# A change to a kernel

A Trainium2 kernel in raw Bass. Each change is traced through the code before it is run; then its result is given, and at the end why.

## The inputs

The reference program's inputs, by name, type and shape:

~~~text
x: float32 [100000, 128]
src: int32 [50000]
dst: int32 [50000]
edge_weight: float32 [50000]
L0_gnn_weight: float32 [128, 128]
L0_gnn_bias: float32 [128]
L1_gnn_W: float32 [8, 128, 128]
L1_gnn_b: float32 [8, 128]
L2_gnn_W_self: float32 [128, 128]
L2_gnn_b_self: float32 [128]
L2_gnn_W_nb: float32 [128, 128]
L2_gnn_b_nb: float32 [128]
L2_gnn_gamma: float32 [128]
L2_gnn_beta: float32 [128]
L3_gnn_W_self: float32 [128, 128]
L3_gnn_b_self: float32 [128]
L3_gnn_W_neigh: float32 [128, 128]
L3_gnn_b_neigh: float32 [128]
~~~

## The kernel

This version passes the check below. Parts that the changes do not touch are left out, as marked.

~~~python
from contextlib import ExitStack, contextmanager
import concourse.bass as bass
from concourse import mybir
F32 = mybir.dt.float32
I32 = mybir.dt.int32
BF16 = mybir.dt.bfloat16
F16 = mybir.dt.float16
ALU = mybir.AluOpType
ACT = mybir.ActivationFunctionType
AX = mybir.AxisListType
P = 128
D = 128
GROUP = 256
BLOCK = 512
PER = BLOCK // P
RING = 8
SLOTS = 4
BIG = 1.0e30
HALF_SCALE = 2048.0
# ... lines 20 to 25 stand in the diff
        self.NB = -(-(n_nodes + GROUP) // (BLOCK * SLOTS)) * SLOTS
        self.NP = self.NB * BLOCK
        self.NG = self.NP // GROUP
        self.NC = -(-n_edges // (P * RING)) * RING
        self.EP = self.NC * P
        self.KEY_PAD = self.NP - GROUP
        self.RB = self.NC // 4
        self.SP = 125
        self.SW = n_edges // self.SP
# ... lines 35 to 40 stand in the diff
    def __init__(self, nc, ctx, d):
        def sb(name, shape, dt):
            return ctx.enter_context(nc.sbuf_tensor(name, shape, dt))
        self.bank = [ctx.enter_context(nc.psum_tensor(f"bank{i}", [P, 512], F32)) for i in range(8)]
        self.iota_free = sb("iota_free", [P, 512], F32)
        self.iota_half = sb("iota_half", [P, 1024], F16)
        self.iota_part = sb("iota_part", [P, 1], F32)
        self.group_base = sb("group_base", [P, d.NG], F32)
        self.ident = sb("ident", [P, P], F32)
        self.before = sb("before", [P, P], F16)
# ... lines 51 to 56 left out
        self.key_dst = sb("key_dst", [P, d.NC], F32)
        self.ev = sb("ev", [P, d.NC], F32)
        self.row_src = sb("row_src", [P, d.NC], I32)
        self.row_dst = sb("row_dst", [P, d.NC], I32)
        self.w_in = sb("w_in", [P, d.NC], F32)
        self.w_alpha = sb("w_alpha", [P, d.NC], F32)
        self.w_mean = sb("w_mean", [P, d.NC], F32)
        self.w_gcn = sb("w_gcn", [P, d.NC], F32)
        self.records = sb("records", [P, d.NC, 4], F32)
        self.s_key = sb("s_key", [P, d.NC], F32)
        self.s_row = sb("s_row", [P, d.NC], I32)
        self.s_ev = sb("s_ev", [P, d.NC], F32)
# ... lines 69 to 74 stand in the diff
        self.w2n = sb("w2n", [P, D], F32)
        self.w3s = sb("w3s", [P, D], F32)
        self.w3n = sb("w3n", [P, D], F32)
# ... lines 78 to 84 left out
def semaphores(nc):
    taken = []
    def take(name):
        taken.append(nc.alloc_semaphore(name))
        return taken[-1]
    yield take
    nc.clear_and_free_semaphores(taken)
    nc.all_engine_barrier()
def chain(engine, semaphore):
    count = [0]
    def link(instruction):
        count[0] += 1
        instruction.then_inc(semaphore, 1)
        engine.wait_ge(semaphore, count[0])
    return link
# ... lines 100 to 109 left out
def phase_constants(nc, d, m):
    with ExitStack() as ctx:
        take = ctx.enter_context(semaphores(nc))
# ... lines 113 to 116 left out
        block = ctx.enter_context(nc.Block())
        @block.gpsimd
        def _(pool):
            nc.gpsimd.iota(iota_i[:], pattern=[[1, 1024]], base=0, channel_multiplier=0).then_inc(iotas, 1)
            nc.gpsimd.iota(part_i[:], pattern=[[0, 1]], base=0, channel_multiplier=1).then_inc(iotas, 1)
        @block.vector
        def _(dve):
            link = chain(dve, done)
            dve.wait_ge(iotas, 2)
            nc.vector.tensor_copy(m.iota_half[:], iota_i[:])
            nc.vector.tensor_copy(m.iota_part[:], part_i[:])
# ... lines 128 to 133 stand in the diff
            nc.vector.tensor_scalar(m.group_base[:], m.iota_free[:, 0:d.NG], float(GROUP), None, ALU.mult)
            nc.vector.tensor_scalar(m.ident[:], m.iota_free[:, 0:P], m.iota_part[:], None, ALU.is_equal)
            nc.vector.tensor_scalar(m.before[:], m.iota_free[:, 0:P], m.iota_part[:], None, ALU.is_gt)
def phase_weights(nc, d, m, a):
    with ExitStack() as ctx:
        take = ctx.enter_context(semaphores(nc))
        def sb(name, shape, dt):
            return ctx.enter_context(nc.sbuf_tensor(name, shape, dt))
# ... lines 142 to 151 left out
        step = take("weights_step")
        block = ctx.enter_context(nc.Block())
# ... lines 154 to 158 left out
        def _(sp):
            for tile, source in singles:
                sp.dma_start(tile[:], source).then_inc(loaded, 16)
            sp.dma_start(rel[:], a["L1_gnn_W"].rearrange("r i o -> i r o")).then_inc(loaded, 16)
            for k in range(3):
                sp.dma_start(rel_b[k:k + 1, :, :], a["L1_gnn_b"].unsqueeze(0)).then_inc(loaded, 16)
                for i, name in enumerate(biases):
                    sp.dma_start(bias[k:k + 1, i, :], a[name].unsqueeze(0)).then_inc(loaded, 16)
            sp.dma_start(m.gamma[:, 0, :], a["L2_gnn_gamma"].partition_broadcast(P)).then_inc(loaded, 16)
            sp.dma_start(m.beta[:, 0, :], a["L2_gnn_beta"].partition_broadcast(P)).then_inc(loaded, 16)
        @block.vector
        def _(dve):
# ... lines 171 to 197 left out
def phase_edges(nc, d, m, a):
    with ExitStack() as ctx:
        take = ctx.enter_context(semaphores(nc))
# ... lines 201 to 203 left out
        rows_f = [ctx.enter_context(nc.sbuf_tensor(f"rowsf_{n}", [P, 4, P], F32)) for n in names[:2]]
# ... lines 205 to 207 left out
        as_float = take("rows_as_float")
        turned = take("rows_turned")
        copied = take("rows_copied")
        masked = take("rows_masked")
        block = ctx.enter_context(nc.Block())
        pieces = rows_pieces(d)
        @block.sync
        def _(sp):
            sp.wait_ge(filled, 1)
            for n, tile in zip(names, rows):
                for k, p0, np_, e0, w in pieces:
                    sp.dma_start(tile[p0:p0 + np_, k, 0:w],
                                 a[n][e0:e0 + (np_ - 1) * P + w].rearrange("(p w) -> p w", w=w)).then_inc(loaded, 16)
        @block.vector
        def _(dve):
# ... lines 223 to 240 left out
        def _(pe):
            pe.wait_ge(as_float, 1)
            for i, tile in enumerate((rows_f[0], rows_f[1], rows[2])):
                for k in range(4):
                    last = nc.tensor.transpose(m.bank[i][:, k * d.RB:(k + 1) * d.RB], tile[0:d.RB, k, :],
                                               m.ident[0:d.RB, 0:d.RB])
            last.then_inc(turned, 1)
def phase_segments(nc, d, m, a, weights_dram):
    SP, SW = d.SP, d.SW
    with ExitStack() as ctx:
        take = ctx.enter_context(semaphores(nc))
        def sb(name, shape, dt=F32):
            return ctx.enter_context(nc.sbuf_tensor(name, shape, dt))
        def sem(name):
            return take(name)
        dst_i, prev_i, next_i = (sb(n, [SP, SW], I32) for n in ("sg_dst", "sg_prev", "sg_next"))
        ev = sb("sg_ev", [SP, SW])
        same_prev, same_next, ends = sb("same_prev", [SP, SW]), sb("same_next", [SP, SW]), sb("seg_ends", [SP, SW])
# ... lines 259 to 267 left out
        filled, loaded, step = sem("sg_filled"), sem("sg_loaded"), sem("sg_step")
        col_ready, row_done, row_ready, col_done = sem("sg_col_ready"), sem("sg_row_done"), sem("sg_row_ready"), sem("sg_col_done")
        shifted, expd, rooted, stored = sem("sg_shifted"), sem("sg_exp"), sem("sg_rooted"), sem("sg_stored")
        w_ready, reloaded, turned = sem("sg_w_ready"), sem("sg_reloaded"), sem("sg_turned")
        deg_ready = sem("sg_deg_ready")
        block = ctx.enter_context(nc.Block())
# ... lines 274 to 295 left out
        def _(dve):
# ... lines 297 to 313 left out
            def scan(k, out, data0, data1, op0, op1, row0, start, backwards):
# ... lines 315 to 319 left out
                first = 0 if backwards else 1
# ... lines 321 to 350 left out
        def _(act):
            act.wait_ge(shifted, 1)
            nc.scalar.activation(alpha[:], ex[:], ACT.Exp).then_inc(expd, 1)
            act.wait_ge(deg_ready, 1)
            nc.scalar.activation(rsq[:], work2[:], ACT.Sqrt).then_inc(rooted, 1)
        @block.tensor
        def _(pe):
# ... lines 358 to 372 left out
            last.then_inc(turned, 1)
def phase_histogram(nc, d, m, norm_dram, sorts):
    with ExitStack() as ctx:
        take = ctx.enter_context(semaphores(nc))
        def sb(name, shape, dt):
            return ctx.enter_context(nc.sbuf_tensor(name, shape, dt))
        def sem(name):
            return take(name)
# ... lines 381 to 387 left out
        incl = sb("incl", [P, 2, d.NG], F32)
        incl_i = sb("incl_i", [P, 2, d.NG], I32)
# ... lines 390 to 395 stand in the diff
        block = ctx.enter_context(nc.Block())
        def hist_ap(k):
            return hist[k // 4][0:d.TH, (k % 4) * P:(k % 4 + 1) * P]
        @block.vector
        def _(dve):
            link = chain(dve, step)
            with dve.Fori(0, d.NC // U) as i:
                for u in range(U):
# ... lines 404 to 409 left out
                    nc.vector.tensor_scalar(oh_dst[:, s, :], m.iota_half[:, 0:d.NG], sorts.dst_group[:, col], None, ALU.is_equal).then_inc(built, 1)
# ... lines 411 to 414 left out
            link(nc.vector.memset(zeros[:], 0.0))
            for k in range(2):
# ... lines 417 to 422 stand in the diff
            nc.vector.tensor_scalar(incl_i[:], incl_i[:], 7, None, ALU.arith_shift_right)
            nc.vector.tensor_scalar(start_i[:, 0, :], start_i[:, 0, :], 7, None, ALU.arith_shift_right)
# ... lines 425 to 432 left out
        def _(act):
            act.wait_ge(at_least_one, 1)
            nc.scalar.activation(deg_r[:], deg[:], ACT.Sqrt).then_inc(rooted, 1)
        @block.tensor
        def _(pe):
            pe.sem_inc(used, 2)
# ... lines 439 to 456 left out
        def _(sp):
            sp.wait_ge(table_ready, 1)
            sp.dma_start(norm_dram.rearrange("(k r l) o -> r k (l o)", k=d.KH, l=P), deg_r[:]).then_inc(stored, 16)
            sp.wait_ge(stored, 16)
class Sorts:
    def __init__(self, nc, ctx, d):
        def sb(name, shape, dt=F32):
            return ctx.enter_context(nc.sbuf_tensor(name, shape, dt))
# ... lines 465 to 470 left out
        self.cut = sb("cut_i", [P, 5, d.NC], I32)
def phase_digits(nc, d, m, s):
    with ExitStack() as ctx:
        take = ctx.enter_context(semaphores(nc))
        step = take("digits_step")
        block = ctx.enter_context(nc.Block())
        @block.vector
        def _(dve):
            link = chain(dve, step)
            for k, key in enumerate((m.key_src, m.key_src, m.key_src, m.key_dst)):
                last = nc.vector.tensor_copy(s.cut[:, k, :], key[:])
            link(last)
            nc.vector.tensor_scalar(s.cut[:, 0, :], s.cut[:, 0, :], 7, None, ALU.arith_shift_right)
            nc.vector.tensor_scalar(s.cut[:, 1, :], s.cut[:, 1, :], 127, None, ALU.bitwise_and)
            nc.vector.tensor_scalar(s.cut[:, 2, :], s.cut[:, 2, :], 8, None, ALU.arith_shift_right)
            link(nc.vector.tensor_scalar(s.cut[:, 3, :], s.cut[:, 3, :], 8, None, ALU.arith_shift_right))
            for k, out in enumerate((s.src_tile, s.src_node, s.src_group, s.dst_group)):
                nc.vector.tensor_copy(out[:], s.cut[:, k, :])
            nc.vector.tensor_copy(m.records[:, :, 0], m.row_dst[:])
            nc.vector.tensor_copy(m.records[:, :, 1], m.key_src[:])
            nc.vector.tensor_copy(m.records[:, :, 2], m.ev[:])
            nc.vector.tensor_copy(m.records[:, :, 3], m.ev[:])
def phase_rank(nc, d, m, s, norm_dram):
    with ExitStack() as ctx:
        take = ctx.enter_context(semaphores(nc))
        def sb(name, shape, dt):
            return ctx.enter_context(nc.sbuf_tensor(name, shape, dt))
        def sem(name):
            return take(name)
        one_hot = sb("rank_hot", [P, 4, d.NG], F16)
        unused = sb("rank_unused", [P, 4, d.NG], BF16)
        index = sb("norm_index", [P, RING], I32)
# ... lines 503 to 505 left out
        index_staged = sem("norm_index_staged")
        past_wait = sem("norm_past_wait")
        gathered = [sem(f"norm_gathered{u}") for u in range(RING)]
        counted, copied, step = sem("rank_counted"), sem("norm_copied"), sem("rank_step")
        block = ctx.enter_context(nc.Block())
        @block.vector
        def _(dve):
# ... lines 513 to 559 left out
        def _(pe):
            def chunk(c, slot):
                pe.wait_ge(hot_built, c + 1)
                wait_from(pe, counted, c)
                wait_from(pe, read, c - 3)
                nc.tensor.matmul(m.bank[slot][:, 0:d.NG], m.before[:], one_hot[:, slot, :], start=True, stop=False)
                nc.tensor.matmul(m.bank[slot][:, 0:d.NG], m.ones_half[:], s.earlier[:, slot, :], start=False,
                                 stop=True).then_inc(ranked, 1)
            for c in range(4):
                chunk(c, c)
            with pe.Fori(1, d.NC // 4) as i:
                for u in range(4):
                    chunk(i * 4 + u, u)
        @block.gpsimd
        def _(pool):
            with pool.Fori(0, d.NC // RING) as i:
                nc.gpsimd.tensor_copy(index[:], m.row_src[:, bass.ds(i * RING, RING)]).then_inc(index_staged, 1)
                pool.wait_ge(index_staged, i + 1)
                pool.sem_inc(past_wait, 1)
                for u in range(RING):
                    nc.gpsimd.indirect_dma_start(
                        out=norms[:, u:u + 1], out_offset=None, in_=norm_dram,
                        in_offset=bass.IndirectOffsetOnAxis(ap=index[:, u:u + 1], axis=0)).then_inc(gathered[u], 16)
                for u in range(RING):
                    pool.wait_ge(gathered[u], (i + 1) * 16)
                nc.gpsimd.tensor_copy(norm_out[:, bass.ds(i * RING, RING)], norms[:]).then_inc(copied, 1)
                pool.wait_ge(copied, i + 1)
                pool.sem_inc(past_wait, 1)
def phase_scatter(nc, d, m, s, sorted_dram):
    with ExitStack() as ctx:
        take = ctx.enter_context(semaphores(nc))
        def sb(name, shape, dt):
            return ctx.enter_context(nc.sbuf_tensor(name, shape, dt))
        def sem(name):
            return take(name)
        index = sb("place_index", [P, 2, RING], I32)
# ... lines 596 to 598 left out
        staged, past_wait = sem("record_staged"), sem("record_past_wait")
        scattered = [[sem(f"scattered{h}_{u}") for u in range(RING)] for h in range(2)]
        all_done, loaded, step = sem("scatter_done"), sem("sorted_loaded"), sem("sorted_step")
        block = ctx.enter_context(nc.Block())
        rounds = d.NC // RING
        @block.gpsimd
        def _(pool):
# ... lines 606 to 629 left out
            pool.sem_inc(all_done, 1)
        @block.sync
        def _(sp):
            sp.wait_ge(all_done, 1)
            sp.dma_start(back[:], sorted_dram.rearrange("(p c) f -> p c f", c=d.NC)).then_inc(loaded, 16)
        @block.vector
        def _(dve):
            link = chain(dve, step)
            dve.wait_ge(loaded, 16)
            nc.vector.tensor_copy(m.s_row[:], back[:, :, 0])
            nc.vector.tensor_copy(m.s_key[:], back[:, :, 1])
            link(nc.vector.tensor_copy(m.s_ev[:], back[:, :, 2]))
            link(nc.vector.tensor_copy(m.s_ev_parts[:, :, 0], m.s_ev[:]))
# ... lines 643 to 648 stand in the diff
        self.k = k + (u - lag) // SLOTS
        self.u = (u - lag) % SLOTS
        self.b = self.k * SLOTS + self.u
        self.pair = self.u % 2
def over_blocks(engine, d, lags, body):
    def known(step):
        def at(lag):
            here = At(step // SLOTS, step % SLOTS, lag)
            return here if 0 <= here.b < d.NB else None
        body(at)
    for step in range(2 * SLOTS):
        known(step)
    with engine.Fori(2, d.NB // SLOTS - 1) as k:
        for u in range(SLOTS):
            body(lambda lag: At(k, u, lag))
    for step in range(d.NB - SLOTS, d.NB + lags):
        known(step)
# ... lines 666 to 672 stand in the diff
    unscale = 1.0 / HALF_SCALE if n_sums == 2 else 1.0
    n_parts = 4 if kind == REL else n_sums
# ... lines 675 to 677 left out
    scale_lag = root_lag + 1
    norm_lag = scale_lag + 1
    out_lag = norm_lag + 1
    with ExitStack() as ctx:
        take = ctx.enter_context(semaphores(nc))
        def sb(name, shape, dt=F32):
            return ctx.enter_context(nc.sbuf_tensor(f"{kind}_{name}", shape, dt))
        def sem(name):
            return take(f"{kind}_{name}")
        index = sb("index", [P, RING], I32)
        raw = sb("raw", [P, RING, D])
# ... lines 689 to 694 stand in the diff
        y = sb("y", [P, SLOTS, PER, D])
        out = sb("out", [P, SLOTS, PER, D])
# ... lines 697 to 718 left out
            shift_u = sb("shift_u", [P, SLOTS, PER])
            stats_u = sb("stats_u", [P, SLOTS, PER, 6])
# ... lines 721 to 726 stand in the diff
        hot_built, pairs_done = sem("hot_built"), sem("pairs_done")
        x_loaded = [sem(f"x_loaded{u}") for u in range(SLOTS)]
        stored = [sem(f"stored{u}") for u in range(SLOTS)]
        agg_summed, agg_copied = sem("agg_summed"), sem("agg_copied")
        x_turned, xt_copied = sem("x_turned"), sem("xt_copied")
        y_ready, summed = sem("y_ready"), sem("summed")
        x_used = sem("x_used") if att else summed
        stats_done, moments_done, rooted, inverted, scaled, normed = (sem(n) for n in (
            "stats_done", "moments_done", "rooted", "inverted", "scaled", "normed"))
        zeroed, step = sem("zeroed"), sem("step")
        if att:
            own_copied, agg_rooted, mean_ready, u_rooted = sem("own_copied"), sem("agg_rooted"), sem("mean_ready"), sem("u_rooted")
            k_step, var_ready, var_rooted, k_ready, t_ready, t_scaled = (sem(n) for n in (
                "k_step", "var_ready", "var_rooted", "k_ready", "t_ready", "t_scaled"))
        agg_ps = m.bank[0:2]
# ... lines 742 to 744 left out
        ev_ps = m.bank[6:8]
        norm_ps = m.bank[7]
        block = ctx.enter_context(nc.Block())
        def slot(c):
            return bass.ds(c % RING, 1)
        def part(c, k):
            return parts[:, bass.ds(c % RING * n_parts + k, 1), :].rearrange("p s f -> p (s f)")
        def flat(ap):
# ... lines 753 to 783 stand in the diff
                here = at(0)
                if here:
                    wait_from(sp, x_used, here.b - SLOTS + 1)
# ... lines 787 to 795 left out
                if here:
                    sp.wait_ge(normed, here.b + 1)
                    if isinstance(here.b, int) and (here.b + 1) * BLOCK > rows_out:
                        p = (rows_out - here.b * BLOCK) // PER
                        sp.dma_start(x_out[here.b * BLOCK:rows_out, :].rearrange("(p j) f -> p (j f)", j=PER),
                                     flat(out[0:p, here.u, :, :])).then_inc(stored[here.u], 16)
                    else:
                        sp.dma_start(x_out[bass.ds(here.b * BLOCK, BLOCK), :].rearrange("(p j) f -> p (j f)", j=PER),
                                     flat(out[:, here.u, :, :])).then_inc(stored[here.u], 16)
            over_blocks(sp, d, out_lag, body)
            for u in range(SLOTS):
                sp.wait_ge(stored[u], 16 * (d.NB // SLOTS))
        @block.scalar
        def _(act):
# ... lines 810 to 812 left out
            def high(c, g):
                act.wait_ge(raw_ready, c + 1)
# ... lines 815 to 824 stand in the diff
                        with act.While(lambda: act.snap(chunk) < act.snap(end[here.u * 2 + h])):
                            act.reg_add(chunk, chunk, 1)
                            high(act.snap(chunk), here.b * 2 + h)
                here = at(1)
                if here:
# ... lines 830 to 834 left out
                    act.wait_ge(agg_summed, here.b + 1)
# ... lines 836 to 840 left out
                    nc.scalar.activation(agg[:, q, :], agg_ps[q][:], ACT.Copy, scale=unscale).then_inc(agg_copied, 1)
# ... lines 842 to 857 left out
                if here and att:
                    act.wait_ge(mean_ready, here.b + 1)
                    nc.scalar.activation(u_norm[:, here.u, :], mean_sq[:, here.u, :], ACT.Sqrt, scale=float(D)).then_inc(u_rooted, 1)
# ... lines 861 to 865 left out
                if here:
                    act.wait_ge(scaled, here.b + 1)
                    wait_from(act, stored[here.u], here.k * 16)
                    for j in range(PER):
# ... lines 870 to 876 stand in the diff
            end = [dve.alloc_register(f"{kind}_dve_end{i}") for i in range(2 * SLOTS)]
            dve.reg_mov(chunk, 0)
            if kind == REL:
                nc.vector.memset(parts[:, 3:RING * n_parts:n_parts, :], 0.0).then_inc(zeroed, 1)
                dve.wait_ge(zeroed, 1)
            def low(c, between=lambda half: None):
                rows = raw[:, slot(c), :].rearrange("p s f -> p (s f)")
                dve.wait_ge(hi_done, c + 1)
                if n_sums == 2:
                    nc.vector.scalar_tensor_tensor(part(c, 1), rows, weight[:, bass.ds(c, 1)], part(c, 0), ALU.mult,
                                                   ALU.subtract).then_inc(raw_free, 1)
# ... lines 888 to 891 left out
                nc.vector.scalar_tensor_tensor(left, rows, weight[:, bass.ds(c, 1)], part(c, 0), ALU.mult,
                                               ALU.subtract).then_inc(raw_free, 1)
# ... lines 894 to 896 left out
                dve.wait_ge(raw_free, c + 1 + RING)
# ... lines 898 to 900 left out
                nc.vector.tensor_tensor(part(c, 2), left, part(c, 1), ALU.subtract).then_inc(low_done, 1)
            def one_hot(c, g, half):
                to = slice(half * (GROUP // 2), (half + 1) * (GROUP // 2))
# ... lines 904 to 914 stand in the diff
                    dve.wait_ge(x_loaded[here.u], (here.k + 1) * 16)
                    if kind == ATT:
                        dve.wait_ge(agg_rooted, here.b + 1)
                        dve.wait_ge(own_copied, here.b + 1)
                        nc.vector.tensor_scalar(inv[:, here.u, :], agg_norm[:, here.u, :], NORM_EPS, None, ALU.add).then_inc(step, 1)
                        nc.vector.tensor_tensor(flat(xb[:, here.u, :, :]), flat(x[:, here.u, :, :]), flat(m.beta[:]), ALU.add).then_inc(x_used, 1)
                        dve.wait_ge(step, here.b * 5 + 1)
                        nc.vector.reciprocal(inv[:, here.u, :], inv[:, here.u, :]).then_inc(step, 1)
                        dve.wait_ge(step, here.b * 5 + 2)
# ... lines 924 to 930 left out
                        last.then_inc(step, 1)
                        dve.wait_ge(step, here.b * 5 + 3)
                        dve.sem_inc(past_dve_wait, 1)
# ... lines 934 to 939 left out
                        dve.wait_ge(step, here.b * 5 + 5)
# ... lines 941 to 946 left out
                    elif not att:
                        nc.vector.scalar_tensor_tensor(flat(y[:, here.u, :, :]), y_ps[here.pair][:], 0.0,
                                                       flat(x[:, here.u, :, :]), ALU.max, ALU.add).then_inc(summed, 1)
                here = at(4)
                if here and att:
# ... lines 952 to 956 left out
                    dve.wait_ge(k_step, here.b * 5 + 2)
                    nc.vector.tensor_tensor(s_sq[:, here.u, :], s_[:, here.u, :], s_[:, here.u, :], ALU.mult).then_inc(k_step, 1)
# ... lines 959 to 965 stand in the diff
                        g = first.b * 2 + h
                        one_hots(dve.snap(chunk), g)
                        with dve.While(lambda: dve.snap(chunk) < dve.snap(end[first.u * 2 + h])):
# ... lines 969 to 975 left out
                if here and att:
# ... lines 977 to 979 left out
                    nc.vector.tensor_tensor(k_[:, here.u, :], k_[:, here.u, :], s_[:, here.u, :], ALU.mult).then_inc(k_step, 1)
                    dve.wait_ge(k_step, here.b * 5 + 5)
                    nc.vector.scalar_tensor_tensor(shift_u[:, here.u, :], mean, -1.0, k_[:, here.u, :], ALU.mult, ALU.mult).then_inc(k_ready, 1)
# ... lines 983 to 999 left out
                if last_one:
                    dve.wait_ge(inverted, last_one.b + 1)
                    nc.vector.scalar_tensor_tensor(shift[:, last_one.u, :], moments[:, last_one.u, :, 0], -1.0,
                                                   scale[:, last_one.u, :], ALU.mult, ALU.mult).then_inc(scaled, 1)
                if here:
                    dve.wait_ge(stats_done, here.b + 1)
                    dve.sem_inc(past_dve_wait, 1)
# ... lines 1007 to 1013 stand in the diff
            end = [pe.alloc_register(f"{kind}_pe_end{i}") for i in range(2 * SLOTS)]
            pe.reg_mov(chunk, 0)
            pe.sem_inc(pairs_done, RING)
            def pair(c, g, h, here, stop):
                window = slice(h * GROUP, (h + 1) * GROUP)
                one_hot = hot[:, slot(c + g), :].rearrange("p s n -> p (s n)")
# ... lines 1020 to 1022 left out
                else:
                    pe.wait_ge(raw_free, c + 1 + RING)
                if kind == REL:
                    nc.tensor.matmul(ev_ps[here.pair][:, window], part(c, 3), one_hot, start=False, stop=stop)
                for k in range(n_sums):
# ... lines 1028 to 1036 stand in the diff
                    for h in range(2):
                        g = here.b * 2 + h
                        for sums in (agg_ps, ev_ps)[:1 + (kind == REL)]:
                            nc.tensor.matmul(sums[here.pair][:, h * GROUP:(h + 1) * GROUP], m.zeros[:, 0:P], m.zeros[:, 0:GROUP],
                                             start=True, stop=False)
                        with pe.While(lambda: pe.snap(chunk) < pe.snap(end[here.u * 2 + h])):
                            pair(pe.snap(chunk), g, h, here, False)
                            pe.reg_add(chunk, chunk, 1)
# ... lines 1045 to 1050 stand in the diff
                        for j in range(PER):
                            last = nc.tensor.transpose(xt_ps[:, j * P:(j + 1) * P], x[:, here.u, j, :], m.ident[:])
                        last.then_inc(x_turned, 1)
                here = at(1)
                if here:
                    q = here.pair
                    sums = y_ps[q]
                    pe.wait_ge(agg_copied, here.b + 1)
# ... lines 1059 to 1065 left out
                    for j in range(PER):
                        window = slice(j * D, (j + 1) * D)
# ... lines 1068 to 1075 left out
                        else:
                            nc.tensor.matmul(own_ps[q][:, window], xT[j], m.w2s[:], start=False, stop=j == PER - 1)
                            last = nc.tensor.matmul(sums[:, window], aggT[j], m.w2n[:], start=True, stop=True)
                    if att:
                        wait_from(pe, agg_rooted, here.b)
# ... lines 1081 to 1087 stand in the diff
def program(nc, *args):
    a = dict(zip(NAMES, args))
    result = args[len(NAMES)]
    d = Dims(a["x"].shape[0], a["src"].shape[0])
# ... lines 1092 to 1097 stand in the diff
        m = Memory(nc, ctx, d)
        with ExitStack() as prep:
            s = Sorts(nc, prep, d)
            phase_constants(nc, d, m)
            phase_weights(nc, d, m, a)
            phase_edges(nc, d, m, a)
            phase_segments(nc, d, m, a, weights_dram)
            phase_digits(nc, d, m, s)
# ... lines 1106 to 1116 stand in the diff
    from concourse.bass_utils import run_bass_kernel_spmd
    nc = bacc.Bacc("TRN2", target_bir_lowering=False, num_devices=1)
    arrays, args = {}, []
    for name in NAMES:
        value = np.ascontiguousarray(inputs[name])
        arrays[f"in_{name}"] = value
        args.append(nc.dram_tensor(f"in_{name}", value.shape, mybir.dt.from_np(value.dtype), kind="ExternalInput").ap())
    args.append(nc.dram_tensor("out_0", arrays["in_x"].shape, F32, kind="ExternalOutput").ap())
# ... lines 1125 to 1127 left out
~~~

## The check

Each version is built for the chip and then run in the instruction-level simulator with its race detector on. The run must end, and the outputs must be finite and agree with the reference within bounds. A version can fail by a data race, a semaphore race, a deadlock, NaN or inf, wrong values, a read of memory that it has not written, or a refusal by the build. The simulator fills memory that was never written with NaN and refuses most reads of bytes that still belong to an earlier tile.

## Change 1, to the kernel above

~~~diff
--- before.py
+++ after.py
@@ -20,6 +20,7 @@
 LN_EPS = 1e-5
 NORM_EPS = 1e-9
 N_REL = 8
+SPAN = 3
 class Dims:
     def __init__(self, n_nodes, n_edges):
         self.N, self.E = n_nodes, n_edges
@@ -35,6 +36,10 @@
         self.TILES = self.NP // P
         self.KH = -(-self.TILES // P)
         self.TH = self.TILES // self.KH
+        self.NQ = self.NB * SPAN
+        self.WT = -(-self.NB // P)
+        self.WP = self.NB // self.WT
+        assert self.WP * self.WT == self.NB
         assert self.KEY_PAD >= n_nodes and self.SP * self.SW == n_edges and self.TH * self.KH == self.TILES
         assert self.NC <= 512 and self.NG <= 512 and self.RB <= P and n_nodes % PER == 0
 class Memory:
@@ -69,6 +74,12 @@
         self.s_ev_parts = sb("s_ev_parts", [P, d.NC, 3], BF16)
         self.end_dst = sb("end_dst", [1, d.NG], I32)
         self.end_src = sb("end_src", [1, d.NG], I32)
+        self.start = sb("start", [1, 2, d.NB], F32)
+        self.regular = sb("regular", [1, 1], I32)
+        self.b_key, self.b_row = sb("b_key", [P, d.NQ], F32), sb("b_row", [P, d.NQ], I32)
+        self.b_gcn, self.b_alpha, self.b_mean = (sb(n, [P, d.NQ], F32) for n in ("b_gcn", "b_alpha", "b_mean"))
+        self.bs_key, self.bs_row, self.bs_ev = sb("bs_key", [P, d.NQ], F32), sb("bs_row", [P, d.NQ], I32), sb("bs_ev", [P, d.NQ], F32)
+        self.first_col = sb("first_col", [P, 3], F32)
         self.w0 = sb("w0", [P, D], F32)
         self.w1 = sb("w1", [P, D], F32)
         self.w2s = sb("w2s", [P, D], F32)
@@ -128,6 +139,8 @@
             nc.vector.memset(m.ones[:], 1.0)
             nc.vector.memset(m.ones_col[:], 1.0)
             nc.vector.memset(m.ones_half[:], 1.0)
+            nc.vector.memset(m.first_col[:, 0:1], 1.0)
+            nc.vector.memset(m.first_col[:, 1:3], 0.0)
             nc.vector.memset(m.zeros[:], 0.0)
             nc.vector.memset(m.eps_col[:], LN_EPS)
             link(nc.vector.tensor_copy(m.iota_free[:], iota_i[:, 0:512]))
@@ -390,6 +403,8 @@
         start_f = sb("start_f", [P, d.NG], F32)
         start_i = sb("start_i", [P, 2, d.NG], I32)
         zeros = sb("h_zeros", [P, d.NG], F32)
+        in_block = sb("in_block", [1, 2, d.NB], F32)
+        most = sb("most", [1, 1], F32)
         built, used, step = sem("hist_built"), sem("hist_used"), sem("hist_step")
         at_least_one, rooted, table_ready, stored = sem("hist_max"), sem("hist_root"), sem("hist_table"), sem("hist_stored")
         hist = m.bank[0:-(-d.KH // 4)]
@@ -417,6 +432,12 @@
                 last = nc.vector.tensor_tensor_scan(incl[:, k, :], m.bank[2 + k][:, 0:d.NG], zeros[:], 0.0, ALU.add, ALU.add)
             link(last)
             nc.vector.tensor_copy(incl_i[:], incl[:])
+            for k in range(2):
+                last = nc.vector.tensor_tensor(m.start[0:1, k, :], incl[0:1, k, 0:d.NG:2], m.bank[2 + k][0:1, 0:d.NG:2], ALU.subtract)
+            link(last)
+            link(nc.vector.tensor_tensor(in_block[:], incl[0:1, :, 1:d.NG:2], m.start[:], ALU.subtract))
+            link(nc.vector.tensor_reduce(most[:], in_block[:], AX.XY, ALU.max))
+            nc.vector.tensor_scalar(m.regular[:], most[:], float(SPAN * P), None, ALU.is_le)
             link(nc.vector.tensor_tensor(start_f[:], incl[:, 0, :], m.bank[2][:, 0:d.NG], ALU.subtract))
             link(nc.vector.tensor_copy(start_i[:, 0, :], start_f[:]))
             link(nc.vector.tensor_copy(start_i[:, 1, :], start_f[:]))
@@ -643,6 +664,97 @@
             link(nc.vector.tensor_tensor(rest[:], m.s_ev[:], m.s_ev_parts[:, :, 0], ALU.subtract))
             link(nc.vector.tensor_copy(m.s_ev_parts[:, :, 1], rest[:]))
             link(nc.vector.tensor_tensor(m.s_ev_parts[:, :, 2], rest[:], m.s_ev_parts[:, :, 1], ALU.subtract))
+def phase_blocks(nc, d, m, starts_dram, flat_dst, flat_src):
+    with ExitStack() as ctx:
+        take = ctx.enter_context(semaphores(nc))
+        def sb(name, shape, dt=F32):
+            return ctx.enter_context(nc.sbuf_tensor(name, shape, dt))
+        def sem(name):
+            return take(name)
+        rows_f = sb("rows_float", [P, 2, d.NC])
+        orders = [(1, flat_dst, [m.key_dst[:], rows_f[:, 0, :], m.w_gcn[:], m.w_alpha[:], m.w_mean[:]],
+                   [m.b_key, m.b_row, m.b_gcn, m.b_alpha, m.b_mean]),
+                  (0, flat_src, [m.s_key[:], rows_f[:, 1, :], m.s_ev[:]], [m.bs_key, m.bs_row, m.bs_ev])]
+        width = SPAN * P
+        recs = [sb(f"recs{o}", [d.RB, 4, P, len(f)]) for o, _, f, _ in orders]
+        wins = [sb(f"wins{o}", [d.WP, d.WT, width, len(f)]) for o, _, f, _ in orders]
+        tails = [sb(f"tails{o}", [1, width, len(f)]) for o, _, f, _ in orders]
+        first_f = sb("first_f", [d.WP, 2, d.WT])
+        at_f = sb("at_f", [d.WP, 2, d.WT])
+        at_i = sb("at_i", [d.WP, 2, d.WT], I32)
+        as_float, turned, copied, step = sem("bl_as_float"), sem("bl_turned"), sem("bl_copied"), sem("bl_step")
+        starts_out, starts_in, tails_ready, flat_out = sem("bl_starts_out"), sem("bl_starts_in"), sem("bl_tails"), sem("bl_flat_out")
+        at_ready, cut, cut_turned, placed = sem("bl_at_ready"), [sem(f"bl_cut{i}") for i in range(2)], sem("bl_cut_turned"), sem("bl_placed")
+        block = ctx.enter_context(nc.Block())
+        fields = [(o, i, k) for i, (o, _, f, _) in enumerate(orders) for k in range(len(f))]
+        cuts = [(o, i, k, j) for o, i, k in fields for j in range(SPAN)]
+        @block.sync
+        def _(sp):
+            sp.dma_start(starts_dram, m.start[0:1, :, :]).then_inc(starts_out, 16)
+            sp.wait_ge(starts_out, 16)
+            for o in range(2):
+                for t in range(d.WT):
+                    sp.dma_start(first_f[:, o, t:t + 1],
+                                 starts_dram[0, o, t * d.WP:(t + 1) * d.WP].unsqueeze(1)).then_inc(starts_in, 16)
+            sp.wait_ge(tails_ready, 1)
+            for i, (o, flat, f, _) in enumerate(orders):
+                n = len(f)
+                sp.dma_start(flat[d.EP * n:(d.EP + width) * n].unsqueeze(0), tails[i][:].rearrange("o e f -> o (e f)")).then_inc(flat_out, 16)
+            for i, (o, flat, f, _) in enumerate(orders):
+                sp.wait_ge(copied, len(fields) if i else len(orders[0][2]))
+                n = len(f)
+                sp.dma_start(flat[0:d.EP * n].rearrange("(k r w) -> r k w", k=4, r=d.RB),
+                             recs[i][:].rearrange("r k e f -> r k (e f)")).then_inc(flat_out, 16)
+        @block.vector
+        def _(dve):
+            link = chain(dve, step)
+            nc.vector.tensor_copy(rows_f[:, 0, :], m.row_src[:])
+            nc.vector.tensor_copy(rows_f[:, 1, :], m.s_row[:]).then_inc(as_float, 1)
+            for i, (o, _, f, _) in enumerate(orders):
+                link(nc.vector.memset(tails[i][:], 0.0))
+                link(nc.vector.memset(tails[i][:, :, 0], -1.0))
+            nc.vector.engine_nop().then_inc(tails_ready, 1)
+            dve.wait_ge(starts_in, 32 * d.WT)
+            for i, (o, _, f, _) in enumerate(orders):
+                last = nc.vector.tensor_scalar(at_f[:, o, :], first_f[:, o, :], float(len(f)), None, ALU.mult)
+            link(last)
+            nc.vector.tensor_copy(at_i[:], at_f[:]).then_inc(at_ready, 1)
+            for x, (o, i, k) in enumerate(fields):
+                dve.wait_ge(turned, x + 1)
+                nc.vector.tensor_copy(recs[i][:, :, :, k], m.bank[x % 4][0:d.RB, :].rearrange("r (k e) -> r k e", k=4)).then_inc(copied, 1)
+            for x, (o, i, k, j) in enumerate(cuts):
+                out = orders[i][3][k][:, j:d.NQ:SPAN]
+                dve.wait_ge(cut_turned, x + 1)
+                if k == 0:
+                    last = nc.vector.tensor_tensor(out, m.bank[4 + x % 4][:, 0:d.NB], m.group_base[:, 0:d.NG:2], ALU.subtract)
+                else:
+                    last = nc.vector.tensor_copy(out, m.bank[4 + x % 4][:, 0:d.NB])
+                last.then_inc(placed, 1)
+        @block.tensor
+        def _(pe):
+            pe.wait_ge(as_float, 1)
+            for x, (o, i, k) in enumerate(fields):
+                wait_from(pe, copied, x - 3)
+                for q in range(4):
+                    last = nc.tensor.transpose(m.bank[x % 4][0:d.RB, q * P:(q + 1) * P],
+                                               orders[i][2][k][:, q * d.RB:(q + 1) * d.RB], m.ident[:])
+                last.then_inc(turned, 1)
+            for x, (o, i, k, j) in enumerate(cuts):
+                pe.wait_ge(cut[i], 16 * d.WT)
+                wait_from(pe, placed, x - 3)
+                for t in range(d.WT):
+                    last = nc.tensor.transpose(m.bank[4 + x % 4][:, t * d.WP:(t + 1) * d.WP],
+                                               wins[i][:, t, j * P:(j + 1) * P, k], m.ident[0:d.WP, 0:d.WP])
+                last.then_inc(cut_turned, 1)
+        @block.gpsimd
+        def _(pool):
+            pool.wait_ge(at_ready, 1)
+            pool.wait_ge(flat_out, 64)
+            for i, (o, flat, f, _) in enumerate(orders):
+                for t in range(d.WT):
+                    nc.gpsimd.indirect_dma_start(
+                        out=wins[i][:, t, :, :].rearrange("p e f -> p (e f)"), out_offset=None, in_=flat.unsqueeze(1),
+                        in_offset=bass.IndirectOffsetOnAxis(ap=at_i[:, o, t:t + 1], axis=0)).then_inc(cut[i], 16)
 GCN, REL, ATT, SAGE = "gcn", "rel", "att", "sage"
 class At:
     def __init__(self, k, u, lag=0):
@@ -666,7 +778,7 @@
 def wait_from(engine, semaphore, value):
     if not isinstance(value, int) or value > 0:
         engine.wait_ge(semaphore, value)
-def phase_layer(nc, d, m, kind, x_in, x_out, rows_out, row, key, weight, ends):
+def phase_layer(nc, d, m, kind, x_in, x_out, rows_out, row, key, weight, ends, b_row, b_key, b_weight):
     att, transposed = kind == ATT, kind in (ATT, SAGE)
     n_sums = 2 if kind in (ATT, SAGE) else 3
     part_type = F16 if n_sums == 2 else BF16
@@ -689,6 +801,9 @@
         parts = sb("parts", [P, RING * n_parts, D], part_type)
         resid = sb("resid", [P, RING, D]) if n_sums == 3 else None
         hot = sb("hot", [P, RING, GROUP], part_type)
+        b_index = sb("b_index", [P, SLOTS * SPAN], I32)
+        b_raw = sb("b_raw", [P, SLOTS * SPAN, D])
+        b_hot = sb("b_hot", [P, 2 * SPAN, BLOCK])
         x = sb("x", [P, SLOTS, PER, D])
         agg = sb("agg", [P, 2, BLOCK])
         xt = sb("xt", [P, 2, BLOCK])
@@ -721,6 +836,8 @@
         past_wait, past_dve_wait = sem("past_wait"), sem("past_dve_wait")
         index_staged = sem("index_staged")
         gathered = [sem(f"gathered{u}") for u in range(RING)]
+        b_gathered = [sem(f"b_gathered{u}") for u in range(SLOTS * SPAN)]
+        b_index_staged, b_hot_built = sem("b_index_staged"), sem("b_hot_built")
         raw_ready, raw_free = sem("raw_ready"), sem("raw_free")
         hi_done, mid_done = sem("hi_done"), sem("mid_done")
         low_done = sem("low_done") if n_sums == 3 else None
@@ -753,31 +870,52 @@
             return ap.rearrange("p j f -> p (j f)")
         @block.gpsimd
         def _(pool):
-            pool.sem_inc(raw_free, RING)
-            half = RING // 2
-            def gather(i, h):
-                nc.gpsimd.tensor_copy(index[:, h * half:(h + 1) * half],
-                                      row[:, bass.ds(i * RING + h * half, half)]).then_inc(index_staged, 1)
-                pool.wait_ge(index_staged, i * 2 + h + 1)
-                for u in range(h * half, (h + 1) * half):
-                    pool.wait_ge(raw_free, i * RING + u + 1)
-                    pool.sem_inc(past_wait, 1)
+            half_b = SLOTS // 2
+            def gather_blocks(k, h):
+                wait_from(pool, agg_summed, (k - 1) * SLOTS + (h + 1) * half_b)
+                window = slice(h * half_b * SPAN, (h + 1) * half_b * SPAN)
+                nc.gpsimd.tensor_copy(b_index[:, window], b_row[:, bass.ds((k * SLOTS + h * half_b) * SPAN, half_b * SPAN)]).then_inc(
+                    b_index_staged, 1)
+                pool.wait_ge(b_index_staged, k * 2 + h + 1)
+                pool.sem_inc(past_wait, 1)
+                for u in range(window.start, window.stop):
                     nc.gpsimd.indirect_dma_start(
-                        out=raw[:, u, :], out_offset=None, in_=x_in,
-                        in_offset=bass.IndirectOffsetOnAxis(ap=index[:, u:u + 1], axis=0)).then_inc(gathered[u], 16)
-            def pass_on(i, h):
-                for u in range(h * half, (h + 1) * half):
-                    pool.wait_ge(gathered[u], (i + 1) * 16)
-                    pool.sem_inc(raw_ready, 1)
-            gather(0, 0)
-            gather(0, 1)
-            pass_on(0, 0)
-            with pool.Fori(1, d.NC // RING) as i:
-                gather(i, 0)
-                pass_on(i - 1, 1)
-                gather(i, 1)
-                pass_on(i, 0)
-            pass_on(d.NC // RING - 1, 1)
+                        out=b_raw[:, u, :], out_offset=None, in_=x_in,
+                        in_offset=bass.IndirectOffsetOnAxis(ap=b_index[:, u:u + 1], axis=0)).then_inc(b_gathered[u], 16)
+            regular = pool.alloc_register(f"{kind}_pool_regular")
+            pool.reg_load(regular, m.regular[0:1, 0:1])
+            with pool.If(pool.snap(regular) > 0):
+                gather_blocks(0, 0)
+                gather_blocks(0, 1)
+                with pool.Fori(1, d.NB // SLOTS) as k:
+                    gather_blocks(k, 0)
+                    gather_blocks(k, 1)
+            with pool.Else():
+                pool.sem_inc(raw_free, RING)
+                half = RING // 2
+                def gather(i, h):
+                    nc.gpsimd.tensor_copy(index[:, h * half:(h + 1) * half],
+                                          row[:, bass.ds(i * RING + h * half, half)]).then_inc(index_staged, 1)
+                    pool.wait_ge(index_staged, i * 2 + h + 1)
+                    for u in range(h * half, (h + 1) * half):
+                        pool.wait_ge(raw_free, i * RING + u + 1)
+                        pool.sem_inc(past_wait, 1)
+                        nc.gpsimd.indirect_dma_start(
+                            out=raw[:, u, :], out_offset=None, in_=x_in,
+                            in_offset=bass.IndirectOffsetOnAxis(ap=index[:, u:u + 1], axis=0)).then_inc(gathered[u], 16)
+                def pass_on(i, h):
+                    for u in range(h * half, (h + 1) * half):
+                        pool.wait_ge(gathered[u], (i + 1) * 16)
+                        pool.sem_inc(raw_ready, 1)
+                gather(0, 0)
+                gather(0, 1)
+                pass_on(0, 0)
+                with pool.Fori(1, d.NC // RING) as i:
+                    gather(i, 0)
+                    pass_on(i - 1, 1)
+                    gather(i, 1)
+                    pass_on(i, 0)
+                pass_on(d.NC // RING - 1, 1)
         @block.sync
         def _(sp):
             def body(at):
@@ -815,10 +953,9 @@
                 act.wait_ge(pairs_done, c + g + 1)
                 nc.scalar.activation(part(c, 0), raw[:, slot(c), :].rearrange("p s f -> p (s f)"), ACT.Copy,
                                      scale=weight[:, bass.ds(c, 1)]).then_inc(hi_done, 1)
-            high(0, 0)
-            def body(at):
+            def body(at, by_block):
                 here = at(0)
-                if here:
+                if here and not by_block:
                     if here.u == 0:
                         act.reg_load(end, ends[0:1, bass.ds(here.b * 2, 2 * SLOTS)])
                     for h in range(2):
@@ -870,7 +1007,13 @@
                         last = nc.scalar.activation(out[:, here.u, j, :], y[:, here.u, j, :], ACT.Identity,
                                                     bias=shift[:, here.u, j:j + 1], scale=scale[:, here.u, j:j + 1])
                     last.then_inc(normed, 1)
-            over_blocks(act, d, norm_lag, body)
+            regular = act.alloc_register(f"{kind}_act_regular")
+            act.reg_load(regular, m.regular[0:1, 0:1])
+            with act.If(act.snap(regular) > 0):
+                over_blocks(act, d, norm_lag, lambda at: body(at, True))
+            with act.Else():
+                high(0, 0)
+                over_blocks(act, d, norm_lag, lambda at: body(at, False))
         @block.vector
         def _(dve):
             chunk = dve.alloc_register(f"{kind}_dve_chunk")
@@ -904,11 +1047,10 @@
                 dve.wait_ge(pairs_done, c + g + 1)
                 return nc.vector.tensor_scalar(hot[:, slot(c + g), to].rearrange("p s n -> p (s n)"), m.iota_half[:, to],
                                                m.group_base[:, bass.ds(g, 1)], key[:, bass.ds(c, 1)], ALU.add, ALU.is_equal)
-            low(0)
             def one_hots(c, g):
                 one_hot(c, g, 0)
                 one_hot(c, g, 1).then_inc(hot_built, 1)
-            def body(at):
+            def body(at, by_block):
                 here = at(node_lag)
                 if here:
                     dve.wait_ge(y_ready, here.b + 1)
@@ -959,7 +1101,13 @@
                     dve.wait_ge(k_step, here.b * 5 + 3)
                     nc.vector.tensor_tensor(s_var[:, here.u, :], s_sq[:, here.u, :], var, ALU.mult).then_inc(var_ready, 1)
                 first = at(0)
-                if first:
+                if first and by_block:
+                    wait_from(dve, agg_summed, first.b - 1)
+                    for j in range(SPAN):
+                        q = bass.ds(first.b * SPAN + j, 1)
+                        nc.vector.tensor_scalar(b_hot[:, first.pair * SPAN + j, :], m.iota_half[:, 0:BLOCK], b_key[:, q], b_weight[:, q],
+                                                ALU.is_equal, ALU.mult).then_inc(b_hot_built, 1)
+                elif first:
                     if first.u == 0:
                         dve.reg_load(end, ends[0:1, bass.ds(first.b * 2, 2 * SLOTS)])
                     for h in range(2):
@@ -1007,7 +1155,13 @@
                     for j in range(PER):
                         last = nc.vector.bn_aggr(moments[:, here.u, j, :], stats[:, here.u, j, :])
                     last.then_inc(moments_done, 1)
-            over_blocks(dve, d, scale_lag, body)
+            regular = dve.alloc_register(f"{kind}_dve_regular")
+            dve.reg_load(regular, m.regular[0:1, 0:1])
+            with dve.If(dve.snap(regular) > 0):
+                over_blocks(dve, d, scale_lag, lambda at: body(at, True))
+            with dve.Else():
+                low(0)
+                over_blocks(dve, d, scale_lag, lambda at: body(at, False))
         @block.tensor
         def _(pe):
             chunk = pe.alloc_register(f"{kind}_pe_chunk")
@@ -1028,9 +1182,20 @@
                     last = nc.tensor.matmul(agg_ps[here.pair][:, window], part(c, k), one_hot, start=False,
                                             stop=stop and k == n_sums - 1)
                 last.then_inc(pairs_done, 1)
-            def body(at):
+            def body(at, by_block):
                 here = at(0)
-                if here:
+                if here and by_block:
+                    wait_from(pe, agg_copied, here.b - 1)
+                    for j in range(SPAN):
+                        u = here.u * SPAN + j
+                        one_hot = b_hot[:, here.pair * SPAN + j, :]
+                        pe.wait_ge(b_hot_built, here.b * SPAN + j + 1)
+                        pe.wait_ge(b_gathered[u], (here.k + 1) * 16)
+                        if kind == REL:
+                            nc.tensor.matmul(ev_ps[here.pair][0:3, :], m.first_col[:], one_hot, start=j == 0, stop=j == SPAN - 1)
+                        last = nc.tensor.matmul(agg_ps[here.pair][:], b_raw[:, u, :], one_hot, start=j == 0, stop=j == SPAN - 1)
+                    last.then_inc(agg_summed, 1)
+                elif here:
                     if here.u == 0:
                         pe.reg_load(end, ends[0:1, bass.ds(here.b * 2, 2 * SLOTS)])
                     wait_from(pe, agg_copied, here.b - 1)
@@ -1045,6 +1210,7 @@
                         pair(pe.snap(chunk), g, h, here, True)
                     pe.wait_ge(pairs_done, pe.snap(chunk) + (here.b * 2 + 2 + RING))
                     pe.sem_inc(agg_summed, 1)
+                if here:
                     if transposed:
                         pe.wait_ge(x_loaded[here.u], (here.k + 1) * 16)
                         wait_from(pe, xt_copied, here.b)
@@ -1081,7 +1247,12 @@
                         for j in range(PER):
                             last = nc.tensor.matmul(norm_ps[:, j:j + 1], square[:, q, j:BLOCK:PER], m.ones_col[:], start=True, stop=True)
                     last.then_inc(y_ready, 1)
-            over_blocks(pe, d, 1, body)
+            regular = pe.alloc_register(f"{kind}_pe_regular")
+            pe.reg_load(regular, m.regular[0:1, 0:1])
+            with pe.If(pe.snap(regular) > 0):
+                over_blocks(pe, d, 1, lambda at: body(at, True))
+            with pe.Else():
+                over_blocks(pe, d, 1, lambda at: body(at, False))
 NAMES = ["x", "src", "dst", "edge_weight", "L0_gnn_weight", "L0_gnn_bias", "L1_gnn_W", "L1_gnn_b", "L2_gnn_W_self",
          "L2_gnn_b_self", "L2_gnn_W_nb", "L2_gnn_b_nb", "L2_gnn_gamma", "L2_gnn_beta", "L3_gnn_W_self",
          "L3_gnn_b_self", "L3_gnn_W_neigh", "L3_gnn_b_neigh"]
@@ -1092,6 +1263,9 @@
     weights_dram = nc.dram_tensor("weights_scratch", [3, d.E], F32).ap()
     norm_dram = nc.dram_tensor("norm_scratch", [d.NP, 1], F32).ap()
     sorted_dram = nc.dram_tensor("sorted_scratch", [d.EP, 4], F32).ap()
+    starts_dram = nc.dram_tensor("starts_scratch", [1, 2, d.NB], F32).ap()
+    flat_dst = nc.dram_tensor("flat_dst_scratch", [(d.EP + SPAN * P) * 5], F32).ap()
+    flat_src = nc.dram_tensor("flat_src_scratch", [(d.EP + SPAN * P) * 3], F32).ap()
     x1 = nc.dram_tensor("x1_scratch", [d.NP, D], F32).ap()
     x2 = nc.dram_tensor("x2_scratch", [d.NP, D], F32).ap()
     with ExitStack() as ctx:
@@ -1106,11 +1280,12 @@
             phase_histogram(nc, d, m, norm_dram, s)
             phase_rank(nc, d, m, s, norm_dram)
             phase_scatter(nc, d, m, s, sorted_dram)
+        phase_blocks(nc, d, m, starts_dram, flat_dst, flat_src)
         by_dst = (m.row_src, m.key_dst)
-        phase_layer(nc, d, m, GCN, a["x"], x1, d.NP, *by_dst, m.w_gcn, m.end_dst)
-        phase_layer(nc, d, m, REL, x1, x2, d.NP, m.s_row, m.s_key, m.s_ev, m.end_src)
-        phase_layer(nc, d, m, ATT, x2, x1, d.NP, *by_dst, m.w_alpha, m.end_dst)
-        phase_layer(nc, d, m, SAGE, x1, result, d.N, *by_dst, m.w_mean, m.end_dst)
+        phase_layer(nc, d, m, GCN, a["x"], x1, d.NP, *by_dst, m.w_gcn, m.end_dst, m.b_row, m.b_key, m.b_gcn)
+        phase_layer(nc, d, m, REL, x1, x2, d.NP, m.s_row, m.s_key, m.s_ev, m.end_src, m.bs_row, m.bs_key, m.bs_ev)
+        phase_layer(nc, d, m, ATT, x2, x1, d.NP, *by_dst, m.w_alpha, m.end_dst, m.b_row, m.b_key, m.b_alpha)
+        phase_layer(nc, d, m, SAGE, x1, result, d.N, *by_dst, m.w_mean, m.end_dst, m.b_row, m.b_key, m.b_mean)
 def kernel(**inputs):
     import numpy as np
     import concourse.bacc as bacc
~~~

### Trace

1. The diff, in order.
- `SPAN = 3`; Dims gains `NQ = NB*3`, `WT`, `WP` and an assert.
- Memory gains `start`, `regular`, eight `[P, NQ]` tables and `first_col`.
- Constants: two memsets of `first_col`.
- Histogram: `in_block`, `most`; writes `m.start`, `m.regular`.
- New `phase_blocks`: banks 0-7, three DRAM scratches, new semaphores.
- Layer: `b_index`, `b_raw`, `b_hot`, `b_gathered`, `b_index_staged`, `b_hot_built`; Pool, ACT, DVE and PE branch on `regular`; PE gets a weighted one-hot matmul.
- Program: scratch tensors, the phase call, new arguments.

2. Dims. `NG = 2*NB <= 512` gives NB <= 256, and NB is a multiple of 4. For NB = 100, WT = 1 and WP = 100. For NB = 132, WT = 2 and WP = 66. For NB = 256, WP = 128. NB is even wherever WT = 2, so the assert holds.

3. Histogram. `m.start[k,b] = incl[2b] - hist[2b]` is the number of edges before block b. `incl[2b+1] - start` is the block's edge count. Each subtract has one PSUM input. Is `incl` finished? `link(last)` on the scans precedes it. Each dependent step through `most` is linked. `m.regular` is written as I32 and first read by `reg_load` two phases later. The previously unlinked `incl_i` copy still has linked DVE operations and waits before the shift. Closed.

4. `phase_blocks`, DVE and SP starts. SP stores `m.start`, waits 16, and loads 2*WT columns at 16 each; DVE waits `32 * d.WT`, the full total. Before that DVE raised `tails_ready` after both linked tail memsets, so SP is not held. `at_f = start * len(f)` reaches at most 65536*5 = 327680, exact in fp32. Does order index 0 mean src? The `start_f` lines use `incl[:, 0, :]` to place the sort, which is by src, and the orders tuple gives src 0. The matmul filling bank 2 is left out.

5. Turning fields. There are eight, x = 0..7, in banks x%4. At x = 4 PE waits `copied >= 1`, so bank 0 has been emptied; x = 7 waits 4. DVE waits `turned >= x+1`. Bank row r, column q*128+e holds field[e, q*RB+r]. The store splits flat as `(k r w)`, so edge (q*RB+r)*128+e lands at that index. Does that match chunk order? `phase_edges` reads rows of P edges and transposes them into column k*RB+r, so dst does. For src, `back` is read as `(p c)`, which looks partition-major; the histogram keeps two start copies, one shifted by 7, consistent with a permuted placement, but the placement lines are left out. The irregular layer path also requires 128 consecutive sorted edges per column, so the same layout serves both.

6. Stores and windows. Tails cover `[EP*n, (EP+384)*n)` and records `[0, EP*n)`, disjoint. `flat_out` reaches 64 after four stores, and Pool waits for 64. SP waits 5 and then 8 on `copied`. A window starting at EP still ends at EP+384, inside the scratch, and every byte was written. Can the gather take `in_=flat.unsqueeze(1)`, rows of one element, with an output of 384*n elements? The index then counts elements, as `at_i` does, and the run is contiguous from it. The printed norm gather has matching widths, so this form is the least supported operand; nothing printed refuses it. Each destination partition gets 7680 or 4608 bytes.

7. Cuts. There are 24, in banks 4+x%4; PE waits `placed >= x-3`, so x = 4 needs 1. `cut[i]` reaches 16*WT only when all its DMAs have landed. Output columns `j:NQ:SPAN` number NB, giving column b*3+j. `b_key` subtracts `group_base[:, 0:NG:2]` = 512b. Tail keys of -1 become negative and match none of 0..511. Keys of a following block are at least 512 and match none either. Rows in the tail are 0, a legal gather index.

8. Pool gathering. `gather_blocks(0, 0)` and `(0, 1)` compute -2 and 0 and do not wait. At k = 1, h = 0 the wait is `agg_summed >= 2`, blocks 0 and 1, exactly those using slots 0-5; h = 1 waits 4 for slots 6-11. At the last k the formula keeps the same spacing. Can the copy into `b_index` overtake a gather still reading it? PE waited `b_gathered[u] >= (k+1)*16` before the matmul that raises `agg_summed`, and the Trainium skill on DMA says the full increment means landed data. Closed.

9. One-hots. Pair p uses slots 3p..3p+2. At b = 2 DVE waits `agg_summed >= 1`, so block 0 no longer reads pair 0; at the last block it waits NB-1. PE waits `b_hot_built >= 3b+j+1`. The scalar pair is F32 twice, which the VectorE page requires to share a dtype. The iota values to 511 are exact in F16.

10. PE sums. Output `[128, 512]` fp32 is one 2 KiB bank. `start=j == 0` opens each of `agg_ps` and `ev_ps`, in different banks, and every column is covered, so the PSUM page's zero-region hazard does not arise. Bank reuse is guarded by `agg_copied >= b-1`. For REL, `first_col` puts the edge sum in row 0 and zeros in rows 1 and 2; formerly three bf16 parts were summed there. The bias has three partitions, so 0:3 suffices on the printed lines. Weights carry any scale that `high` previously applied, so `unscale` still fits.

11. Removed waits. In the regular path `raw_free`, `hi_done`, `mid_done` and `pairs_done` are neither waited for nor needed, since `raw`, `parts` and `hot` are unused. `high(0, 0)` and `low(0)` moved into the Else branches, beside their producer. All four engines load the same flag. Does one engine need another's irregular semaphore? ACT's next stage waits `agg_summed`, which the last matmul raises. Closed.

12. Cycle check. PE block b needs DVE hot b and Pool round k; Pool round k needs blocks of round k-1; DVE hot b needs PE block b-2. All point backwards. The lag definition is left out, but the same order governed the old one-hots.

13. Space. The layer grows by 6144 + 12288 + 48 bytes per partition, and Memory by at most about 27 KiB. `phase_blocks` runs after `prep` is freed. Visible totals stay well under the skill's usable limit.

14. Weighing. No certain fault was found. The riskiest new access is the element-indexed window gather, closed for ordering by `pool.wait_ge(flat_out, 64)` and for bounds by the tail. The forecast is a pass, with builder treatment of that gather and the unseen scatter placement as residual risks.

Verdict before the run: it passes the check (chance of passing: 71 in 100).

### Result

The version passed the check.

## Why change 1 passed

A near version failed with a semaphore race:

~~~text
SemaphoreRace: PE (I-1587) waits for semaphore $109 bl_cut >= 32, which can be met by Pool (I-1684) (incremented it to 16), Pool (I-1687) (incremented it to 32) and also by Pool (I-1690) (incremented it to 48), Pool (I-1693) (incremented it to 64): on hardware the wait may pass after either.
~~~

From that version to this one:

~~~diff
--- before.py
+++ after.py
@@ -685,5 +685,5 @@
         as_float, turned, copied, step = sem("bl_as_float"), sem("bl_turned"), sem("bl_copied"), sem("bl_step")
         starts_out, starts_in, tails_ready, flat_out = sem("bl_starts_out"), sem("bl_starts_in"), sem("bl_tails"), sem("bl_flat_out")
-        at_ready, cut, cut_turned, placed = sem("bl_at_ready"), sem("bl_cut"), sem("bl_cut_turned"), sem("bl_placed")
+        at_ready, cut, cut_turned, placed = sem("bl_at_ready"), [sem(f"bl_cut{i}") for i in range(2)], sem("bl_cut_turned"), sem("bl_placed")
         block = ctx.enter_context(nc.Block())
         fields = [(o, i, k) for i, (o, _, f, _) in enumerate(orders) for k in range(len(f))]
@@ -741,5 +741,5 @@
                 last.then_inc(turned, 1)
             for x, (o, i, k, j) in enumerate(cuts):
-                pe.wait_ge(cut, 16 * d.WT * (i + 1))
+                pe.wait_ge(cut[i], 16 * d.WT)
                 wait_from(pe, placed, x - 3)
                 for t in range(d.WT):
@@ -755,5 +755,5 @@
                     nc.gpsimd.indirect_dma_start(
                         out=wins[i][:, t, :, :].rearrange("p e f -> p (e f)"), out_offset=None, in_=flat.unsqueeze(1),
-                        in_offset=bass.IndirectOffsetOnAxis(ap=at_i[:, o, t:t + 1], axis=0)).then_inc(cut, 16)
+                        in_offset=bass.IndirectOffsetOnAxis(ap=at_i[:, o, t:t + 1], axis=0)).then_inc(cut[i], 16)
 GCN, REL, ATT, SAGE = "gcn", "rel", "att", "sage"
 class At:
~~~

The riskiest place is PE reading `wins[i]` while the gathers of both orders are in flight. Pool issues them without waiting between them. In the near version all of them raised one `cut`, and PE waited `16 * d.WT * (i + 1)`. The message shows increments to 16, 32, 48 and 64, so four gathers ran and `d.WT` was 2. For order 0 the wait was for 32, which I-1684 and I-1687 were meant to supply, but increments of I-1690 and I-1693 could fill the count first. PE would then transpose a window that had not landed.

The deciding rule is in the message and in the Trainium skill's DMA page: engines finish independently, so with DMAs that share a semaphore and are not ordered against each other a wait on it for less than the total of all of them does not prove which data landed.

This version raises `cut[i]` and waits `pe.wait_ge(cut[i], 16 * d.WT)`. That is the whole total of that semaphore, 32 here, and the other order cannot add to it. The other shared counts follow the same rule: `pool.wait_ge(flat_out, 64)` covers four stores, and `dve.wait_ge(starts_in, 32 * d.WT)` covers all 2*WT loads.

On a chip. No chip run of this version is shown, and a pass in the simulator leaves that open.

The trace in hindsight. Step 7 decided it: "`cut[i]` reaches 16*WT only when all its DMAs have landed". It did not say that a semaphore shared by both orders would break this, and step 14 credited only `flat_out` and the tail.

Step 3 is false: "first read by `reg_load` two phases later". Rank, scatter and blocks lie between, so the layer is four phases later. Its "Each subtract has one PSUM input" is also false: the `in_block` subtract reads `incl` and `m.start`, both in SBUF, so it has none. Step 4's "both linked tail memsets" undercounts: the loop links four, two for each order.

Step 9 is false: "at the last block it waits NB-1". `first.b - 1` at b = NB-1 is NB-2.

The pass settles, for the simulator, the builder's acceptance of the element-indexed gather in step 6 and the space in step 13, where no full total was formed. Step 5's src placement rested on left-out lines.

To carry over. When a change issues several DMAs without waits between them and consumes them in groups, check that each group's wait equals the full total of its own semaphore, or that every increment it does not count is ordered after the wait or after the increments it counts.
